# A change to a kernel

A Trainium2 kernel in raw Bass. Each change is traced through the code before it is run; then its result is given, and at the end why.

## The inputs

From the reference program:

~~~python
kernel_name = 'mk_xattn_ffn_d2_seqx_r8_a2c2e6'
~~~

The reference program's inputs, by name, type and shape:

~~~text
x: float32 [4, 256, 128]
ctx_1024: float32 [4, 256, 128]
mask_BxSxS2_ik1: int32 [4, 256, 256]
L0_xattn_wq: float32 [128, 128]
L0_xattn_bq: float32 [128]
L0_xattn_wk: float32 [128, 128]
L0_xattn_bk: float32 [128]
L0_xattn_wv: float32 [128, 128]
L0_xattn_bv: float32 [128]
L0_xattn_wo: float32 [128, 128]
L0_xattn_bo: float32 [128]
L0_xattn_pos_bias: float32 [256, 256]
L0_xattn_gamma: float32 [128]
L0_xattn_beta: float32 [128]
L0_xattn_w1: float32 [128, 512]
L0_xattn_b1: float32 [512]
L0_xattn_w2: float32 [512, 128]
L0_xattn_b2: float32 [128]
L0_ffn_w_gate: float32 [512, 128]
L0_ffn_w_up: float32 [512, 128]
L0_ffn_w_down: float32 [128, 512]
L1_xattn_Wq: float32 [128, 128]
L1_xattn_bq: float32 [128]
L1_xattn_Wk: float32 [128, 128]
L1_xattn_bk: float32 [128]
L1_xattn_Wv: float32 [128, 128]
L1_xattn_bv: float32 [128]
L1_xattn_Wo: float32 [128, 128]
L1_xattn_bo: float32 [128]
L1_ffn_w_red: float32 [128, 16]
L1_ffn_wg: float32 [8, 16]
L1_ffn_W1: float32 [8, 128, 256]
L1_ffn_b1: float32 [8, 256]
L1_ffn_W2: float32 [8, 256, 128]
L1_ffn_b2: float32 [8, 128]
~~~

## The kernel

This version passes the check below. Parts that the changes do not touch are left out, as marked.

~~~python
from contextlib import ExitStack
import concourse.bass as bass
import numpy as np
from concourse import mybir
F32, F16, BF16 = mybir.dt.float32, mybir.dt.float16, mybir.dt.bfloat16
I32, U32 = mybir.dt.int32, mybir.dt.uint32
ACT = mybir.ActivationFunctionType
ALU = mybir.AluOpType
AX = mybir.AxisListType
P = 128
B, T, D = 4, 256, 128
TILES = T // P
# ... lines 13 to 18 left out
QUADS = NH // 4
# ... lines 20 to 22 left out
MAGIC = 12582912.0
BIG = 61440.0
# ... lines 25 to 31 left out
SEG = {}
NW = 0
for _name, _n in SEGS:
    SEG[_name] = (NW, NW + _n)
# ... lines 36 to 42 left out
NBC = NB // P
LO_ROW = 32
CSEGS = [("ident", P), ("esel", NBC), ("lo_b", 1), ("iota", 2 * NE), ("lo_q", 1), ("lo_k", 1), ("lo_2", 1), ("lo_16", 1), ("sel", P),
         ("band", 2 * T), ("cols", 3), ("wredT", P), ("wgT", NE)]
CSEG = {}
# ... lines 48 to 51 left out
LN_IN, LN_A, LN_OUT, LN_FFN, LN_ATT, LN_MOE = range(6)
NLN = 6
SEL_ROW = 32
R_IN, R_A, R_ATT = range(3)
# ... lines 56 to 58 left out
def nth(stage, b):
    return stage * B + b + 1
# ... lines 61 to 89 left out
def build_program(nc, x, ctx_rows, ctx_cols, mask, consts, pos, gamma, beta, bias, kbias, mbias, ffw, weights, out):
    scope = ExitStack()
    with scope:
        def sb(name, shape, dt=F32):
            return scope.enter_context(nc.sbuf_tensor(name, shape, dt))
        sig = {n: scope.enter_context(nc.semaphore(n)) for n in SIGNALS}
        ps = scope.enter_context(nc.psum_tensor("ps", [P, 8, 512], F32))
        x_in = sb("x_in", [P, B, TILES, D])
# ... lines 98 to 100 left out
        beta_b = sb("beta_b", [P, D])
        brow16 = sb("brow16", [P, P], F16)
        esel = sb("esel", [P, NBC], F16)
        kb16 = sb("kb16", [P, QUADS * P], F16)
# ... lines 105 to 108 left out
        bias_in = sb("bias_in", [2 * LO_ROW, P])
        bias_h = sb("bias_h", [2 * LO_ROW, P], F16)
# ... lines 111 to 113 left out
        w16 = sb("w16", [P, 2, NW], F16)
        ffw16 = sb("ffw16", [P, 3, HID], F16)
        ident = cst[:, CSEG["ident"][0]:CSEG["ident"][1]]
        id16 = sb("id16", [P, P], F16)
        idbig = sb("idbig", [P, P], BF16)
# ... lines 119 to 126 left out
        def c(name, rows=P):
            a, b_ = CSEG[name]
            return cst[0:rows, a:b_]
        def wf32(name):
            a, b_ = SEG[name]
            if name in ("m1", "m2"):
                return stage[:, :] if name == "m1" else stage2[:, :]
            return wf[:, HID + a:HID + b_]
# ... lines 135 to 164 left out
        posmax = sb("posmax", [P, TILES])
        ewT = sb("ewT", [P, 2, TILES, T], F16)
# ... lines 167 to 185 left out
        posw = y_mem[:, 0:TILES * T].rearrange("p (t n) -> p t n", t=TILES)
        ew = y_mem[:, TILES * T:2 * TILES * T].rearrange("p (t n) -> p t n", t=TILES)
# ... lines 188 to 194 left out
        th = sb("th", [P, B, TILES, D])
        half = B * TILES * 2 * D
        eb = eb_oT[:, 0:half].rearrange("p (b t n) -> p b t n", b=B, t=TILES)
# ... lines 198 to 204 left out
        eb16 = hid_xm[:, 0:2 * half].rearrange("p (a b t n) -> p a b t n", a=2, b=B, t=TILES)
# ... lines 206 to 214 left out
        rden = sb("rden", [P, B, TILES, D])
        y = sb("y", [P, B, TILES, D])
        xb, x1, x2 = x_in, emb, y
        attn, y0, x3, nb, res = th, rden, xb, ctx_in, ctx_in
        ind = rden[:, :, :, :].rearrange("p b t n -> p (b t n)").bitcast(BF16).rearrange("p (b t n) -> p b t n", b=B, t=TILES)
        cnt = th[:, :, :, :].rearrange("p b t n -> p (b t n)")
# ... lines 221 to 241 left out
        ohT = sb("ohT", [P, B, T], F16)
        picksum = sb("picksum", [P, 2, D])
        def bank(b, k):
            return ps[:, 2 * b + k, :]
        def score_bank(u):
            return ps[:, u % 2, :]
        def tail_bank(b):
            return ps[:, 7 if b < B - 1 else 6, :]
        def pair(b):
            return ps[:, 2 * b:2 * b + 2, :]
        block = scope.enter_context(nc.Block())
        @block.sync
        def _(sp):
# ... lines 255 to 262 stand in the diff
            sp.dma_start(beta_b[:, :], beta.partition_broadcast(P)).then_inc(sig["l_gb"], 16)
            for name in ("w1", "w2"):
                a, z = SEG[name]
                sp.dma_start(wf32(name), weights[:, a:z]).then_inc(sig["l_" + name], 16)
            sp.dma_start(kb_in[:, :], kbias).then_inc(sig["l_mbias"], 16)
            sp.dma_start(mbias_in[:, :], mbias).then_inc(sig["l_mbias"], 16)
            sp.dma_start(ctxT_in, ctx_cols).then_inc(sig["l_ctxT"], 16)
            for name in ("wk", "wv", "wq", "wo1", "m1", "m2"):
                a, z = SEG[name]
                sp.dma_start(wf32(name), weights[:, a:z]).then_inc(sig["l_" + name], 16)
            sp.wait_ge(sig["qkv_lo"], 1)
            sp.wait_ge(sig["w_lo"], 1)
            sp.wait_ge(sig["w_lo_pool"], 2)
            sp.dma_start(mask_in, mask).then_inc(sig["l_mask"], 16)
            for b in range(B):
                sp.wait_ge(sig["y_out"], TILES * (b + 1))
                sp.dma_start(out[b], res[:, b]).then_inc(sig["l_out"], 16)
            sp.wait_ge(sig["l_out"], 16 * B)
        @block.gpsimd
        def _(pool):
# ... lines 283 to 286 left out
            nc.gpsimd.memset(all_masked[:, 0:1], -(T - 1) * BIG)
            nc.gpsimd.memset(all_masked[:, 1:2], -(T - 1) * 4 * BIG)
            nc.gpsimd.memset(roots[:, :], 0.5).then_inc(sig["ones_ready"], 1)
# ... lines 290 to 294 left out
            def rstd_of(ln, b):
                pool.wait_ge(sig["ln_moments"], nth_norm(ln, b))
                if ln in NMR_TURN:
                    nc.gpsimd.tensor_scalar(nmean[:, ln, b, :], moments[:, ln, b, :, 0], -1.0, 0.0, ALU.mult, ALU.add)
                nc.gpsimd.tensor_scalar(vareps[:, ln, b, :], moments[:, ln, b, :, 1], EPS, 1.0, ALU.add,
                                        ALU.mult).then_inc(sig["ln_vareps"], 1)
                pool.wait_ge(sig["ln_vareps"], nth_norm(ln, b))
                nc.gpsimd.tensor_tensor(rstd[:, ln, b, :], vareps[:, ln, b, :], halfs[:, 0:TILES],
                                        ALU.pow).then_inc(sig["ln_rstd"], 1)
            def rows_shift(ln, b):
                pool.wait_ge(sig["ln_rstd"], nth_norm(ln, b))
                nc.gpsimd.tensor_tensor(nmr[:, ln, b, :], nmean[:, ln, b, :], rstd[:, ln, b, :], ALU.mult)\
                    .then_inc(sig["ln_nmr"], 1)
            def split_lo(name, n):
                a, z = SEG[name]
                pool.wait_ge(sig["w_hi"], n)
                nc.gpsimd.tensor_tensor(w16[:, 1, a:z], wf32(name), w16[:, 0, a:z], ALU.subtract)\
                    .then_inc(sig["w_lo_pool"], 1)
            def split_lo_quarter(name, n, quarter):
                a, z = SEG[name]
                step = (z - a) // 4
                cols = slice(quarter * step, (quarter + 1) * step)
                pool.wait_ge(sig["w_hi"], n)
                nc.gpsimd.tensor_tensor(w16[:, 1, a:z][:, cols], wf32(name)[:, cols], w16[:, 0, a:z][:, cols], ALU.subtract)\
# ... lines 319 to 349 stand in the diff
            split_lo("wo1", 8)
            pool.wait_ge(sig["ffw_c"], 1)
            nc.gpsimd.tensor_scalar(ffw16[:, :, :].rearrange("p k n -> p (k n)"), ffw_in[:, :, :].rearrange("p k n -> p (k n)"),
                                    -MAGIC, 1.0, ALU.add, ALU.mult).then_inc(sig["ffw_ready"], 1)
            pool.wait_ge(sig["ctxT_hi"], 1)
            nc.gpsimd.tensor_tensor(ctxT[:, 1], ctxT_in, ctxT[:, 0], ALU.subtract).then_inc(sig["ctxT_ready"], 1)
            for first in range(0, B, 2):
                for b in (first, first + 1):
                    rstd_of(LN_OUT, b)
                for b in (first, first + 1):
                    rstd_of(LN_FFN, b)
                    rows_shift(LN_FFN, b)
            pool.wait_ge(sig["gscale"], 1)
# ... lines 363 to 368 left out
            nc.gpsimd.tensor_scalar(resmask[:, :, :, :].rearrange("p a t n -> p (a t n)"),
                                    ind[:, :, :, :].rearrange("p a t n -> p (a t n)"), -4 * BIG, 0.0, ALU.mult, ALU.add)\
                .then_inc(sig["resmask"], 1)
            pool.wait_ge(sig["resmask"], 1)
            for b in range(B):
                ins = nc.gpsimd.tensor_tensor(resmask[:, b], resmask[:, b], colmask[:, b].unsqueeze(1).to_broadcast(
                    [P, TILES, T]), ALU.add)
            ins.then_inc(sig["resmask"], 1)
            for b in range(B):
                pool.wait_ge(sig["ascale"], nth(1, b))
                nc.gpsimd.tensor_scalar(g[:, b, 0], g[:, b, 0], amax[:, b, 3, 0:1], MAGIC, ALU.mult, ALU.add)\
# ... lines 380 to 382 left out
            for b in range(B):
                rstd_of(LN_ATT, b)
            def router_part(step):
# ... lines 386 to 395 left out
                if step == 4:
                    nc.gpsimd.tensor_scalar(router16[:, 0], router[:, :], 1.0, 0.0, ALU.mult, ALU.add)\
                        .then_inc(sig["router_step"], 1)
                if step == 5:
                    nc.gpsimd.tensor_tensor(router16[:, 1], router[:, :], router16[:, 0], ALU.subtract)\
                        .then_inc(sig["router_ready"], 1)
            def shift_rows(n):
# ... lines 403 to 406 left out
                for t in range(TILES):
                    ins = nc.gpsimd.tensor_scalar(
                        spread[:, n % 2, t].rearrange("p (g r) -> p g r", g=4)[:, :, 28:32],
                        mx[:, b, 4 * quad:4 * quad + 4, t:t + 1].to_broadcast([P, 4, 4]),
                        -1.0 / (4 * BIG), 0.0, ALU.mult, ALU.add)
                ins.then_inc(sig["spread"], 1)
            def separated_keys(n):
# ... lines 414 to 417 left out
                for k in range(4):
                    part = slice(32 * k, 32 * k + 32)
                    ins = nc.gpsimd.tensor_scalar(kz[part, n % KRING, k], ka[part, b, quad], 1.0, 0.0, ALU.mult, ALU.add)
# ... lines 421 to 428 left out
            for n in range(B * QUADS):
                if n in POOL_ROOTS:
                    rstd_of(LN_MOE, POOL_ROOTS.index(n))
# ... lines 432 to 444 left out
                    split_lo_quarter("m2", 10, M2_AT.index(n))
            for b in range(len(POOL_ROOTS), B):
                rstd_of(LN_MOE, b)
                rows_shift(LN_MOE, b)
        @block.scalar
        def _(act):
            nc_act = nc.scalar.activation
            act.dma_start(ctx_in[:, 0], ctx_rows[:, 0]).then_inc(sig["l_c0"], 16)
            act.dma_start(bias_in[:, :], bias).then_inc(sig["l_bias"], 16)
            act.dma_start(cst[:, 0:CSEG["iota"][0]], consts[:, 0:CSEG["iota"][0]]).then_inc(sig["l_id"], 16)
            for b in range(1, B):
                act.dma_start(ctx_in[:, b], ctx_rows[:, b]).then_inc(sig[f"l_c{b}"], 16)
            def split_hi(name):
# ... lines 458 to 486 stand in the diff
            for name in ("w1", "w2", "wk", "wv", "wq", "wo1"):
                split_hi(name)
            for b in range(B):
                act.wait_ge(sig["turned"], nth(T_Y, b))
                nc_act(colsY[:, 0, b], bank(b, 1)[:, 0:T], ACT.Copy).then_inc(sig["cols_hi"], 1)
            def act_rows(ln, b, src):
                act.wait_ge(sig["ln_nmr"], NMR_TURN[ln] * B + b + 1)
                for t in range(TILES):
                    ins = nc_act(rows[:, b, t], src(t), ACT.Identity, scale=rstd[:, ln, b, t:t + 1],
                                 bias=nmr[:, ln, b, t:t + 1])
                ins.then_inc(sig["rows_act"], 1)
            for b in range(B):
                act.wait_ge(sig["turned"], nth(T_A, b))
                nc_act(a32[:, b], bank(b, 1)[:, 0:T], ACT.Identity, scale=gamma_col, bias=beta_col)
                nc_act(colsN[:, 0, b], bank(b, 1)[:, 0:T], ACT.Identity, scale=gamma_col, bias=beta_col)\
                    .then_inc(sig["cols_hi"], 1)
            act.wait_ge(sig["l_ctxT"], 16)
            nc_act(ctxT[:, 0], ctxT_in, ACT.Copy).then_inc(sig["ctxT_hi"], 1)
            split_hi("m1")
            for b in range(B):
                act.wait_ge(sig["hid_mm"], b + 1)
                nc_act(hid16[:, 0, b], pair(b), ACT.Relu).then_inc(sig["hid_hi"], 1)
            act.wait_ge(sig["count_mm"], 1)
            act.wait_ge(sig["ones_ready"], 1)
            act.wait_ge(sig["cols_zero"], 2)
            for a in range(2):
                cols = slice(2 * a, 2 * a + 2)
                nc_act(ones_cols[SEL_ROW:SEL_ROW + 1, cols].rearrange("p b n -> p (b n)"), bank(a, 1)[SEL_ROW:SEL_ROW + 1],
                       ACT.Relu, scale=BIG, bias=all_masked[SEL_ROW:SEL_ROW + 1, 0:1])
                nc_act(colmask[:, cols].rearrange("p b n -> p (b n)"), bank(a, 1), ACT.Relu, scale=4 * BIG,
                       bias=all_masked[:, 1:2], accum_out=mask_sums[:, 2 * a:2 * a + 1])
                ins = nc_act(cnt[:, a * 2 * T:(a + 1) * 2 * T], bank(a, 1), ACT.Copy, accum_out=mask_sums[:, 2 * a + 1:2 * a + 2])
            ins.then_inc(sig["colmask"], 1)
            nc_act(silu_junk[:, :], all_masked[:, 0:1], ACT.Silu)
            def key_hi(b, half_no):
                act.wait_ge(sig["kproj"], half_no * B + b + 1)
                nc_act(kh[:, b].rearrange("p h n -> p (h n)"), bank(b, 1), ACT.Copy).then_inc(sig["ka_hi"], 1)
            for b in range(B):
                act.wait_ge(sig["vproj"], b + 1)
                for t in range(TILES):
                    ins = nc_act(va[:, b, t, :, 0:DK],
                                 bank(b, 1)[:, t * D:(t + 1) * D].rearrange("p (h k) -> p h k", h=NH), ACT.Copy)
                ins.then_inc(sig["va_ready"], 1)
            def round_rows(b):
                act.wait_ge(sig["ascale"], nth(0, b))
                for t in range(TILES):
                    ins = nc_act(rows[:, b, t], rows[:, b, t], ACT.Copy, scale=amax[:, b, 1, t:t + 1], bias=MAGIC)
# ... lines 534 to 542 left out
            for b in range(B):
                act.wait_ge(sig["turned"], nth(T_QUANT, b))
                nc_act(qT[:, b], bank(b, 0)[:, 0:T], ACT.Copy, bias=-MAGIC).then_inc(sig["q1T_ready"], 1)
            def round_gated(b):
                act.wait_ge(sig["ascale"], nth(1, b))
                nc_act(g[:, b, 1], g[:, b, 1], ACT.Copy, scale=amax[:, b, 3, 1:2], bias=MAGIC).then_inc(sig["q2_act"], 1)
            for u, (b, t) in enumerate(GU_ORDER):
# ... lines 550 to 553 left out
                nc_act(silu[:, b], bank(b, 0), ACT.Silu, scale=fac[:, b, 0, t:t + 1]).then_inc(sig["silu"], 1)
# ... lines 555 to 558 left out
            for b in range(B):
                act.wait_ge(sig["q2T_mm"], b + 1)
                nc_act(gT[:, b].rearrange("p t c n -> p (t c n)"), pair(b).rearrange("p a n -> p (a n)"), ACT.Copy,
                       bias=-MAGIC).then_inc(sig["q2T_ready"], 1)
            split_hi("m2")
# ... lines 564 to 566 left out
            for b in range(B):
                act.wait_ge(sig["turned"], nth(T_QUERY, b))
                nc_act(colsA[:, 0, b], bank(b, 0)[:, 0:T], ACT.Copy).then_inc(sig["cols_hi"], 1)
# ... lines 570 to 580 left out
            def tail_act(b, step):
                tb = tail_bank(b)
                if step == 2:
                    act.wait_ge(sig["turned"], nth_of_tail(T_TAIL, b, False))
                    nc_act(colsY[:, 0, b], tb[:, 0:T], ACT.Copy).then_inc(sig["cols_hi"], 1)
                if step == 4:
                    act.wait_ge(sig["turned"], nth_of_tail(T_TAIL, b, True))
                    nc_act(colsN[:, 0, b], tb[:, 0:T], ACT.Copy).then_inc(sig["cols_hi"], 1)
                if step == 6:
                    act.wait_ge(sig["topix"], b + 1)
                    for t in range(TILES):
                        ins = nc_act(ejunk[:, b, t], logits[:, b, t], ACT.Exp, bias=ntop[:, b, t:t + 1],
# ... lines 593 to 595 left out
                    nc_act(ohT[0:2 * NE, b], tb[0:2 * NE, 0:T], ACT.Copy).then_inc(sig["ohT"], 1)
            def shifted_query(n):
# ... lines 598 to 600 left out
                nc_act(qb[:, n % 2], ps[:, 6, 0:T], ACT.Copy).then_inc(sig["qb"], 1)
            shifted_query(0)
            def onehot_copy(b, half):
# ... lines 604 to 606 left out
                nc_act(oh[:, b % 2, 4 * half:4 * half + 4].rearrange("p e n -> p (e n)"),
                       pair(ONEHOT_PAIRS[b]).rearrange("p a n -> p (a n)"), ACT.Copy).then_inc(sig["oh"], 1)
            for n in range(B * QUADS):
                for k in range(4):
# ... lines 611 to 616 left out
                    nc_act(pt[:, head % PRING].rearrange("p t n -> p (t n)"), ps[:, 2 + head % 2, :], ACT.Exp,
# ... lines 618 to 627 left out
            def gelu(b):
                act.wait_ge(sig["moe_h"], b + 1)
                nc_act(gelu32[:, b].rearrange("p c n -> p (c n)"), bank(b, 0), ACT.Gelu).then_inc(sig["gelu"], 1)
                act.wait_ge(sig["gelu"], b + 1)
                nc_act(gelu16[:, 0, b], gelu32[:, b], ACT.Copy).then_inc(sig["gelu_hi"], 1)
# ... lines 633 to 647 left out
        def _(dve):
# ... lines 649 to 656 left out
                    ins = V.bn_aggr(moments[:, ln, b, t], stats[:, ln, b, t])
                ins.then_inc(sig["ln_moments"], 1)
            def ln_rows(ln, b, src):
                dve.wait_ge(sig["ln_rstd"], nth_norm(ln, b))
                for t in range(TILES):
                    ins = V.tensor_scalar(rows[:, b, t], src(t), moments[:, ln, b, t, 0:1], rstd[:, ln, b, t:t + 1],
                                          ALU.subtract, ALU.mult)
                ins.then_inc(sig["rows_ready"], 1)
            def lo_part(dst, src, hi, done):
                V.tensor_tensor(dst, src, hi, ALU.subtract).then_inc(sig[done], 1)
            def split_lo(name, n):
                a, z = SEG[name]
                dve.wait_ge(sig["w_hi"], n)
# ... lines 670 to 681 stand in the diff
                ln_moments(LN_IN, b)
            def input_centred(b):
                dve.wait_ge(sig["ln_moments"], nth_norm(LN_IN, b))
                for t in range(TILES):
                    ins = V.tensor_scalar(rows[:, b, t], x_in[:, b, t], moments[:, LN_IN, b, t, 0:1], None, ALU.subtract)
                ins.then_inc(sig["rows_ready"], 1)
            def embedded(b):
                dve.wait_ge(sig["rows_ready"], nth(R_IN, b))
                dve.wait_ge(sig["ln_rstd"], nth_norm(LN_IN, b))
                dve.wait_ge(sig[f"l_c{b}"], 16)
                for t in range(TILES):
# ... lines 693 to 724 stand in the diff
                V.tensor_scalar(kmx[:, b, 1:2], kmx[:, b, 0:1], bk_col, -1.0, ALU.add, ALU.mult)\
# ... lines 726 to 752 stand in the diff
            for b in range(B):
                dve.wait_ge(sig["attn_mm"], b + 1)
                ln_stats(LN_A, b, lambda t: bank(b, 0)[:, t * D:(t + 1) * D])
                ln_moments(LN_A, b)
            for b in range(B):
                ln_rows(LN_A, b, lambda t: bank(b, 0)[:, t * D:(t + 1) * D])
            for b in range(B):
                dve.wait_ge(sig["cols_hi"], nth(C_A, b))
                lo_part(colsN[:, 1, b], a32[:, b], colsN[:, 0, b], "cols_ready")
            dve.wait_ge(sig["mbias_hi"], 1)
            V.scalar_tensor_tensor(kb16[0:2, :], kb_h[:, :], c("lo_2", 2), kb_in[:, :], ALU.mult, ALU.add)\
                .then_inc(sig["mbias_ready"], 1)
            dve.wait_ge(sig["mbias_hi"], 2)
            dve.wait_ge(sig["cols_zero"], 2)
            V.scalar_tensor_tensor(mbias16[0:2 * NE, :], mbias_h[:, :], c("lo_16", 2 * NE), mbias_in[:, :], ALU.mult, ALU.add)\
# ... lines 768 to 775 left out
            for b in range(B):
                dve.wait_ge(sig["hid_hi"], b + 1)
                V.scalar_tensor_tensor(hid16[:, 1, b].rearrange("p c n -> p (c n)"), pair(b).rearrange("p a n -> p (a n)"),
                                       0.0, hid16[:, 0, b].rearrange("p c n -> p (c n)"), ALU.max, ALU.subtract)\
                    .then_inc(sig["hid_ready"], 1)
            for first in range(0, B, 2):
# ... lines 782 to 786 left out
                for b in two:
                    dve.wait_ge(sig["xb"], b + 1)
                    dve.wait_ge(sig["ln_moments"], nth_norm(LN_OUT, b))
                    for t in range(TILES):
                        ins = V.scalar_tensor_tensor(nb[:, b, t], bank(b, 0)[:, t * D:(t + 1) * D],
                                                     moments[:, LN_OUT, b, t, 0:1], gamma_b[:, :], ALU.subtract, ALU.mult)
                    ins.then_inc(sig["nb"], 1)
                for b in two:
                    dve.wait_ge(sig["nb"], b + 1)
                    dve.wait_ge(sig["ln_rstd"], nth_norm(LN_OUT, b))
                    for t in range(TILES):
                        ins = V.scalar_tensor_tensor(x1[:, b, t], nb[:, b, t], rstd[:, LN_OUT, b, t:t + 1], xb[:, b, t],
                                                     ALU.mult, ALU.add)
# ... lines 800 to 805 left out
            def key_lo(b, half_no):
                dve.wait_ge(sig["ka_hi"], half_no * B + b + 1)
                V.scalar_tensor_tensor(ka[:, b, 2 * half_no:2 * half_no + 2].rearrange("p h n -> p (h n)"),
                                       kh[:, b].rearrange("p h n -> p (h n)"), c("lo_k"), bank(b, 1), ALU.mult, ALU.add)\
                    .then_inc(sig["ka_ready"], 1)
            def quant_scale(b, row):
# ... lines 812 to 814 left out
                dve.wait_ge(sig["amaxc"], nth(row // 2, b))
                V.reciprocal(amax[:, b, row + 1, :], amax[:, b, row, :]).then_inc(sig["ascale"], 1)
            for b in range(B):
                dve.wait_ge(sig["rows_act"], nth(NMR_TURN[LN_FFN], b))
                V.tensor_reduce(amax[:, b, 0, :], rows[:, b], AX.X, ALU.max, apply_absolute_value=True)\
# ... lines 820 to 825 left out
            V.tensor_tensor(fac[:, :, 0:2, :], amax[:, :, 0:1, :].to_broadcast([P, B, 2, TILES]),
                            mean[:, 0:2].unsqueeze(1).unsqueeze(3).to_broadcast([P, B, 2, TILES]), ALU.mult)\
                .then_inc(sig["gscale"], 1)
            def gate_max(u):
                b, t = GU_ORDER[u]
                dve.wait_ge(sig["g"], u + 1)
                V.tensor_reduce(amax[:, b, 2, t:t + 1], g[:, b, t], AX.X, ALU.max, apply_absolute_value=True)\
# ... lines 833 to 849 left out
            V.tensor_tensor(flag_f[:, 0:2], mask_sums[0:1, 0:2], mask_sums[0:1, 2:4], ALU.add).then_inc(sig["flag_ready"], 1)
# ... lines 851 to 875 left out
            for b in range(B):
                if b > 1:
                    key_lo(b, 1)
                dve.wait_ge(sig["cols_hi"], nth(C_QUERY, b))
# ... lines 880 to 885 left out
            def head_max(n, i):
# ... lines 887 to 890 left out
                V.tensor_reduce(mx[:, b, head:head + 2, t], score_bank(4 * n + i).rearrange("p (h n) -> p h n", h=2),
                                AX.X, ALU.max).then_inc(sig["smax"], 1)
# ... lines 893 to 901 left out
            def tail_dve(b, step):
                tb = tail_bank(b)
                if step < TILES:
                    heads = tb.rearrange("p (h r) -> p h r", h=NH)
                    dve.wait_ge(sig["oR_mm"], TILES * b + step + 1)
                    V.reciprocal(oden[:, b, step], heads[:, :, DK]).then_inc(sig["oden"], 1)
# ... lines 908 to 914 left out
                if step == 3:
                    dve.wait_ge(sig["wo1_mm"], b + 1)
                    V.tensor_tensor(x3[:, b].rearrange("p t n -> p (t n)"), tb[:, 0:T],
                                    x2[:, b].rearrange("p t n -> p (t n)"), ALU.add).then_inc(sig["x3"], 1)
# ... lines 919 to 960 left out
            def gates(b):
                dve.wait_ge(sig["expsum"], b + 1)
                V.reciprocal(score[:, b], esum[:, b]).then_inc(sig["score"], 1)
# ... lines 964 to 968 left out
            def gelu_lo(b):
                dve.wait_ge(sig["gelu_hi"], b + 1)
                lo_part(gelu16[:, 1, b], gelu32[:, b], gelu16[:, 0, b], "gelu_ready")
                for t in range(TILES):
                    ins = V.scalar_tensor_tensor(y0[:, b, t], bank(b, 1)[:, t * D:(t + 1) * D], score[:, b, t:t + 1],
                                                 x3[:, b, t], ALU.mult, ALU.add)
                ins.then_inc(sig["y0"], 1)
            def pick(u):
# ... lines 977 to 982 left out
                V.tensor_tensor(picked[:, u % 2], pair(pair_of).rearrange("p a (e n) -> p (a e) n", n=D),
                                wsel[:, b, t].unsqueeze(2).to_broadcast([P, NE, D]), ALU.mult)\
# ... lines 985 to 988 left out
                V.tensor_reduce(picksum[:, u % 2], picked[:, u % 2].rearrange("p e n -> p n e"), AX.X, ALU.add)\
# ... lines 990 to 992 left out
                V.tensor_tensor(res[:, b, t], picksum[:, u % 2], y0[:, b, t], ALU.add).then_inc(sig["y_out"], 1)
# ... lines 994 to 1015 left out
            for u in range(3, B * TILES):
                pick(u)
        @block.tensor
        def _(pe):
            def mm(dst, lhsT, rhs, start, stop):
                return nc.tensor.matmul(dst, lhsT, rhs, start=start, stop=stop, skip_group_check=True)
            def product(dst, lhsT, rhs, start=True, stop=True):
                for n, (i, j) in enumerate(PASSES):
                    ins = mm(dst, lhsT(i), rhs(j), start and n == 0, stop and n == len(PASSES) - 1)
                return ins
            def transposed(dst, src):
                return nc.tensor.transpose(dst, src, ident)
            def row_bias(dst, name, k=0, stop=True):
                return mm(dst, chosen(name, k, P), brow16[:, :], False, stop)
# ... lines 1030 to 1052 stand in the diff
                    tok = slice(t * P, (t + 1) * P)
                    dst = bank(b, 1)[:, t * D:(t + 1) * D]
                    product(dst, lambda i: colsA[:, i, b, tok], lambda j: w("qkv", j)[:, 2 * D:3 * D], stop=False)
                    ins = row_bias(dst, "qkv", 2)
                ins.then_inc(sig["kT_mm"], 1)
                for t in range(TILES):
                    tok = slice(t * P, (t + 1) * P)
                    dst = bank(b, 0)[:, t * 2 * D:(t + 1) * 2 * D]
                    product(dst, lambda i: colsA[:, i, b, tok], lambda j: w("qkv", j)[:, 0:2 * D], start=t == 0,
# ... lines 1062 to 1086 stand in the diff
                    ins = transposed(bank(b, 1)[:, t * P:(t + 1) * P], y[:, b, t])
                ins.then_inc(sig["turned"], 1)
            pe.wait_ge(sig["w_lo"], 1)
            pe.wait_ge(sig["id_ready"], 1)
            for b in range(B):
                pe.wait_ge(sig["cols_ready"], nth(C_Y, b))
                for t in range(TILES):
                    tok = slice(t * P, (t + 1) * P)
                    dst = bank(b, 0)[:, t * D:(t + 1) * D]
                    product(dst, lambda i: colsY[:, i, b, tok], lambda j: w("wo", j), stop=False)
                    mm(dst, colsA[:, 0, b, tok], id16[:, :], False, False)
                    mm(dst, colsA[:, 1, b, tok], id16[:, :], False, False)
                    ins = row_bias(dst, "bo")
                ins.then_inc(sig["attn_mm"], 1)
            for b in range(B):
                pe.wait_ge(sig["rows_ready"], nth(R_A, b))
# ... lines 1103 to 1106 left out
            for b in range(B):
                pe.wait_ge(sig["cols_ready"], nth(C_A, b))
                for k in range(HC):
                    dst = bank(b, k // 2)[:, (k % 2) * T:(k % 2 + 1) * T]
                    product(dst, lambda i: w("w1", i)[:, k * P:(k + 1) * P], lambda j: colsN[:, j, b], stop=False)
# ... lines 1112 to 1114 left out
            for b in range(B):
                pe.wait_ge(sig["hid_ready"], b + 1)
                for t in range(TILES):
                    tok = slice(t * P, (t + 1) * P)
                    dst = bank(b, 0)[:, t * D:(t + 1) * D]
                    for k in range(HC):
                        product(dst, lambda i: hid16[:, i, b, k, tok], lambda j: w("w2", j)[:, k * D:(k + 1) * D],
                                start=k == 0, stop=False)
                    mm(dst, colsN[:, 0, b, tok], id16[:, :], False, False)
                    mm(dst, colsN[:, 1, b, tok], id16[:, :], False, False)
# ... lines 1125 to 1133 left out
            def keys(b, half_no):
                for i in range(2):
                    k = 2 * half_no + i
                    dst = bank(b, 1)[:, i * T:(i + 1) * T]
                    product(dst, lambda i: w("wk", i)[:, k * P:(k + 1) * P], lambda j: ctxT[:, j, b], stop=False)
                    ins = mm(dst, kb16[:, k * P:(k + 1) * P], ones_cols[:, b], False, True)
# ... lines 1140 to 1144 left out
            for b in range(B):
                for t in range(TILES):
                    tok = slice(t * P, (t + 1) * P)
                    dst = bank(b, 1)[:, t * D:(t + 1) * D]
                    product(dst, lambda i: ctxT[:, i, b, tok], lambda j: w("wv", j), stop=False)
# ... lines 1150 to 1160 left out
            for u, (b, t) in enumerate(GU_ORDER):
                tok = slice(t * P, (t + 1) * P)
# ... lines 1163 to 1168 left out
                mm(bank(b, 1), qT[:, b, tok], ffw16[:, 1], True, True).then_inc(sig["gu_mm"], 1)
# ... lines 1170 to 1187 left out
            for b in range(B):
                pe.wait_ge(sig["rows_ready"], nth(R_ATT, b))
# ... lines 1190 to 1194 left out
            def queries(b):
                pe.wait_ge(sig["cols_ready"], nth(C_QUERY, b))
# ... lines 1197 to 1217 left out
            def shift(n):
# ... lines 1219 to 1224 left out
                mm(ps[:, 6, 0:T], id16[:, :], qa[:, b, quad], False, True).then_inc(sig["shift_mm"], 1)
            def shifted_scores(n, k, masked):
# ... lines 1227 to 1232 left out
                for t in range(TILES):
                    tok = slice(t * P, (t + 1) * P)
# ... lines 1235 to 1253 left out
            def tail_step(b, step):
# ... lines 1255 to 1271 left out
                if step == 3:
                    pe.wait_ge(sig["w_lo_pool"], 6)
                    pe.wait_ge(sig["cols_ready"], nth_of_tail(C_TAIL, b, False))
                    for t in range(TILES):
                        tok = slice(t * P, (t + 1) * P)
# ... lines 1277 to 1280 left out
                if step == 4:
                    pe.wait_ge(sig["rows_act"], nth(NMR_TURN[LN_MOE], b))
# ... lines 1283 to 1285 left out
                if step == 5:
                    pe.wait_ge(sig["router_ready"], 1)
                    pe.wait_ge(sig["cols_ready"], nth_of_tail(C_TAIL, b, True))
                    for t in range(TILES):
                        tok = slice(t * P, (t + 1) * P)
# ... lines 1291 to 1362 left out
            def outputs(u):
                b, t = divmod(u, TILES)
                tok = slice(t * P, (t + 1) * P)
# ... lines 1366 to 1407 left out
def kernel(x, ctx_1024, mask_BxSxS2_ik1, L0_xattn_wq, L0_xattn_bq, L0_xattn_wk, L0_xattn_bk, L0_xattn_wv, L0_xattn_bv,
# ... lines 1409 to 1424 left out
    pos = np.ascontiguousarray(np.asarray(L0_xattn_pos_bias).reshape(TILES, P, T).transpose(1, 0, 2))
# ... lines 1426 to 1446 left out
    bias = np.concatenate([
# ... lines 1448 to 1452 left out
    bias = np.zeros((2 * LO_ROW, P), np.float32)
# ... lines 1454 to 1478 left out
~~~

## The check

Each version is built for the chip and then run in the instruction-level simulator with its race detector on. The run must end, and the outputs must be finite and agree with the reference within bounds. A version can fail by a data race, a semaphore race, a deadlock, NaN or inf, wrong values, a read of memory that it has not written, or a refusal by the build. The simulator fills memory that was never written with NaN and refuses most reads of bytes that still belong to an earlier tile.

## Change 1, to the kernel above

~~~diff
--- before.py
+++ after.py
@@ -255,8 +255,8 @@
             for b in range(B):
                 sp.dma_start(x_in[:, b], x[b]).then_inc(sig[f"l_x{b}"], 16)
             sp.dma_start(wf32("qkv"), weights[:, SEG["qkv"][0]:SEG["qkv"][1]]).then_inc(sig["l_qkv"], 16)
+            sp.dma_start(posw[:, :, :], pos).then_inc(sig["l_pos"], 16)
             sp.dma_start(cst[:, CSEG["iota"][0]:], consts[:, CSEG["iota"][0]:]).then_inc(sig["l_cst"], 16)
-            sp.dma_start(posw[:, :, :], pos).then_inc(sig["l_pos"], 16)
             sp.dma_start(wf32("wo"), weights[:, SEG["wo"][0]:SEG["wo"][1]]).then_inc(sig["l_wo"], 16)
             sp.dma_start(ffw_in[:, :, :], ffw).then_inc(sig["l_ffw"], 16)
             sp.dma_start(gamma_b[:, :], gamma.partition_broadcast(P)).then_inc(sig["l_gb"], 16)
@@ -319,31 +319,31 @@
                     .then_inc(sig["w_lo_pool"], 1)
             for b in range(B):
                 rstd_of(LN_IN, b)
-            pool.wait_ge(sig["w_hi"], 1)
-            a, z = SEG["qkv"]
-            nc.gpsimd.tensor_tensor(w16[:, 1, a:z], wf32("qkv"), w16[:, 0, a:z], ALU.subtract).then_inc(sig["qkv_lo"], 1)
-            pool.wait_ge(sig["l_pos"], 16)
             pool.wait_ge(sig["l_cst"], 16)
-            nc.gpsimd.tensor_tensor(posw[:, :, :], posw[:, :, :], c("band").rearrange("p (a n) -> p a n", a=TILES),
-                                    ALU.mult).then_inc(sig["pos_masked"], 1)
             nc.gpsimd.tensor_tensor(wgsq[:, :], c("wgT", NG), c("wgT", NG), ALU.mult).then_inc(sig["wgsq"], 1)
-            pool.wait_ge(sig["l_gb"], 32)
-            pool.wait_ge(sig["rows_ready"], nth(R_IN, B - 1))
-            for b in range(B):
-                for t in range(TILES):
-                    ins = nc.gpsimd.tensor_tensor(xb[:, b, t], x_in[:, b, t], beta_b[:, :], ALU.add)
-                ins.then_inc(sig["xb"], 1)
+            for b in range(B):
+                pool.wait_ge(sig["eb_hi"], b + 1)
+                nc.gpsimd.tensor_tensor(eb16[:, 1, b], eb[:, b], eb16[:, 0, b], ALU.subtract).then_inc(sig["eb_lo"], 1)
+            a, z = SEG["wo"]
+            pool.wait_ge(sig["w_hi"], 2)
+            nc.gpsimd.tensor_tensor(w16[:, 1, a:z], wf32("wo"), w16[:, 0, a:z], ALU.subtract).then_inc(sig["w_lo"], 1)
+            split_lo("w1", 3)
+            split_lo("w2", 4)
+            for b in range(B):
+                pool.wait_ge(sig["ysig"], b + 1)
+                nc.gpsimd.tensor_tensor(y[:, b], th[:, b], rden[:, b], ALU.mult).then_inc(sig["y"], 1)
+            for b in range(B):
+                rstd_of(LN_A, b)
             pool.wait_ge(sig["ffscale"], 1)
             for k in range(3):
                 ins = nc.gpsimd.tensor_scalar(ffw_in[:, k], ffw_in[:, k], wscale[:, k:k + 1], MAGIC, ALU.mult, ALU.add)
             ins.then_inc(sig["ffw_r"], 1)
-            split_lo("w1", 3)
-            split_lo("w2", 4)
-            for b in range(B):
-                pool.wait_ge(sig["ysig"], b + 1)
-                nc.gpsimd.tensor_tensor(y[:, b], th[:, b], rden[:, b], ALU.mult).then_inc(sig["y"], 1)
-            for b in range(B):
-                rstd_of(LN_A, b)
+            pool.wait_ge(sig["l_gb"], 32)
+            pool.wait_ge(sig["rows_ready"], nth(R_IN, B - 1))
+            for b in range(B):
+                for t in range(TILES):
+                    ins = nc.gpsimd.tensor_tensor(xb[:, b, t], x_in[:, b, t], beta_b[:, :], ALU.add)
+                ins.then_inc(sig["xb"], 1)
             split_lo("wk", 5)
             split_lo("wv", 6)
             split_lo("wq", 7)
@@ -458,29 +458,44 @@
                 a, z = SEG[name]
                 act.wait_ge(sig["l_" + name], 16)
                 nc_act(w16[:, 0, a:z], wf32(name), ACT.Copy).then_inc(sig["w_hi"], 1)
-            split_hi("qkv")
-            for b in range(B):
+            def embedded_hi(b):
                 act.wait_ge(sig["turned"], nth(T_EMB, b))
                 nc_act(colsA[:, 0, b], bank(b, 0)[:, 0:T], ACT.Copy).then_inc(sig["cols_hi"], 1)
-            act.wait_ge(sig["pos_max"], 1)
-            for t in range(TILES):
-                nc_act(ew[:, t], posw[:, t], ACT.Exp, bias=posmax[:, t:t + 1]).then_inc(sig["ew_done"], 1)
-            act.wait_ge(sig["ewT_mm"], 1)
-            nc_act(ewT[:, 0], bank(3, 1).rearrange("p (a n) -> p a n", a=TILES), ACT.Copy).then_inc(sig["ewT_hi"], 1)
-            split_hi("wo")
-            act.wait_ge(sig["l_ffw"], 16)
-            for k in range(3):
+            def weight_sum(k):
                 if k:
                     act.wait_ge(sig["absum"], k)
                 nc_act(junk[:, :], ffw_in[:, k], ACT.Abs, accum_out=absum[:, k:k + 1]).then_inc(sig["absum"], 1)
-            for b in range(B):
+            def exponentials(b):
                 act.wait_ge(sig["kshift"], b + 1)
                 qk = bank(b, 0).rearrange("p (t n) -> p t n", t=TILES)
                 nc_act(th[:, b], qk[:, :, 0:D], ACT.Tanh, scale=0.5)
                 nc_act(eb[:, b, :, D:2 * D], qk[:, :, D:2 * D], ACT.Exp).then_inc(sig["ek"], 1)
-            for b in range(B):
+            def exponentials_hi(b):
                 act.wait_ge(sig["ekv"], b + 1)
                 nc_act(eb16[:, 0, b], eb[:, b], ACT.Copy).then_inc(sig["eb_hi"], 1)
+            split_hi("qkv")
+            embedded_hi(0)
+            embedded_hi(1)
+            act.wait_ge(sig["pos_max"], 1)
+            for t in range(TILES):
+                nc_act(ew[:, t], posw[:, t], ACT.Exp, bias=posmax[:, t:t + 1]).then_inc(sig["ew_done"], 1)
+            embedded_hi(2)
+            act.wait_ge(sig["ewT_mm"], 1)
+            nc_act(ewT[:, 0], bank(3, 1).rearrange("p (a n) -> p a n", a=TILES), ACT.Copy).then_inc(sig["ewT_hi"], 1)
+            embedded_hi(3)
+            act.wait_ge(sig["l_ffw"], 16)
+            weight_sum(0)
+            exponentials(0)
+            weight_sum(1)
+            exponentials(1)
+            exponentials_hi(0)
+            exponentials(2)
+            exponentials_hi(1)
+            exponentials(3)
+            exponentials_hi(2)
+            exponentials_hi(3)
+            weight_sum(2)
+            split_hi("wo")
             act.wait_ge(sig["l_mbias"], 32)
             nc_act(kb_h[:, :], kb_in[:, :], ACT.Copy).then_inc(sig["mbias_hi"], 1)
             nc_act(mbias_h[:, :], mbias_in[:, :], ACT.Copy).then_inc(sig["mbias_hi"], 1)
@@ -670,12 +685,14 @@
                 lo_part(w16[:, 1, a:z], wf32(name), w16[:, 0, a:z], "w_lo")
             V.memset(brow16[:, :].bitcast(F32), 0.0)
             V.memset(kb16[:, :].bitcast(F32), 0.0).then_inc(sig["bias_split"], 1)
-            dve.wait_ge(sig["l_bias"], 16)
-            V.tensor_copy(bias_h[:, :], bias_in[:, :]).then_inc(sig["bias_split"], 1)
-            dve.wait_ge(sig["l_id"], 16)
-            V.tensor_copy(esel[:, :], c("esel"))
-            dve.wait_ge(sig["bias_split"], 2)
-            V.scalar_tensor_tensor(brow16[0:2 * LO_ROW, :], bias_h[:, :], c("lo_b", 2 * LO_ROW), bias_in[:, :], ALU.mult, ALU.add)                .then_inc(sig["bias_split"], 1)
+            def biases():
+                dve.wait_ge(sig["l_bias"], 16)
+                V.tensor_copy(bias_h[:, :], bias_in[:, :]).then_inc(sig["bias_split"], 1)
+                dve.wait_ge(sig["l_id"], 16)
+                V.tensor_copy(esel[:, :], c("esel"))
+                dve.wait_ge(sig["bias_split"], 2)
+                V.scalar_tensor_tensor(brow16[0:2 * LO_ROW, :], bias_h[:, :], c("lo_b", 2 * LO_ROW), bias_in[:, :], ALU.mult,
+                                       ALU.add).then_inc(sig["bias_split"], 1)
             def input_stats(b):
                 dve.wait_ge(sig[f"l_x{b}"], 16)
                 ln_stats(LN_IN, b, lambda t: x_in[:, b, t])
@@ -693,32 +710,10 @@
                     ins = V.scalar_tensor_tensor(emb[:, b, t], rows[:, b, t], rstd[:, LN_IN, b, t:t + 1], ctx_in[:, b, t],
                                                  ALU.mult, ALU.add)
                 ins.then_inc(sig["emb"], 1)
-            input_stats(0)
-            input_stats(1)
-            input_centred(0)
-            input_centred(1)
-            embedded(0)
-            input_stats(2)
-            input_centred(2)
-            embedded(1)
-            input_stats(3)
-            input_centred(3)
-            embedded(2)
-            embedded(3)
-            for b in range(B):
+            def embedded_lo(b):
                 dve.wait_ge(sig["cols_hi"], nth(C_EMB, b))
                 lo_part(colsA[:, 1, b], bank(b, 0)[:, 0:T], colsA[:, 0, b], "cols_ready")
-            dve.wait_ge(sig["l_cst"], 16)
-            V.tensor_copy(id16[:, :], ident)
-            V.tensor_scalar(idbig[:, :], ident, BIG, None, ALU.mult)
-            V.tensor_copy(kb16[SEL_ROW:SEL_ROW + 1, :].rearrange("p (k n) -> p k n", k=QUADS),
-                          c("sel")[SEL_ROW:SEL_ROW + 1].unsqueeze(1).to_broadcast([1, QUADS, P])).then_inc(sig["id_ready"], 1)
-            dve.wait_ge(sig["pos_masked"], 1)
-            V.tensor_reduce(posmax[:, :], posw[:, :, :], AX.X, ALU.max, negate=True).then_inc(sig["pos_max"], 1)
-            for b in range(B):
-                if b == 2:
-                    dve.wait_ge(sig["ewT_hi"], 1)
-                    lo_part(ewT[:, 1], bank(3, 1).rearrange("p (a n) -> p a n", a=TILES), ewT[:, 0], "ewT_ready")
+            def key_shift(b):
                 dve.wait_ge(sig["kT_mm"], b + 1)
                 V.tensor_reduce(kmx[:, b, 0:1], bank(b, 1)[:, T:2 * T], AX.X, ALU.max).then_inc(sig["kmax"], 1)
                 dve.wait_ge(sig["kmax"], b + 1)
@@ -726,27 +721,67 @@
                     .then_inc(sig["kmaxb"], 1)
                 dve.wait_ge(sig["kmaxb"], b + 1)
                 V.tensor_scalar(kdiag[:, b], ident, kmx[:, b, 1:2], None, ALU.mult).then_inc(sig["kdiag"], 1)
-            split_lo("wo", 2)
+            def exponential_values(b):
+                dve.wait_ge(sig["ek"], b + 1)
+                V.scalar_tensor_tensor(eb[:, b, :, 0:D], eb[:, b, :, D:2 * D], 0.5,
+                                       bank(b, 1)[:, 0:2 * D].rearrange("p (t n) -> p t n", t=TILES), ALU.mult, ALU.mult)\
+                    .then_inc(sig["ekv"], 1)
+            def quotient(b):
+                nd = bank(b, 0).rearrange("p (t n) -> p t n", t=TILES)
+                dve.wait_ge(sig["numden"], b + 1)
+                V.reciprocal(rden[:, b], nd[:, :, D:2 * D])
+                V.scalar_tensor_tensor(th[:, b], th[:, b], 1.0, nd[:, :, 0:D], ALU.add, ALU.mult)\
+                    .then_inc(sig["ysig"], 1)
+            input_stats(0)
+            input_centred(0)
+            input_stats(1)
+            input_centred(1)
+            embedded(0)
+            a, z = SEG["qkv"]
+            dve.wait_ge(sig["w_hi"], 1)
+            lo_part(w16[:, 1, a:z], wf32("qkv"), w16[:, 0, a:z], "qkv_lo")
+            embedded(1)
+            biases()
+            embedded_lo(0)
+            dve.wait_ge(sig["l_pos"], 16)
+            dve.wait_ge(sig["l_cst"], 16)
+            V.tensor_tensor(posw[:, :, :], posw[:, :, :], c("band").rearrange("p (a n) -> p a n", a=TILES), ALU.mult)\
+                .then_inc(sig["pos_masked"], 1)
+            dve.wait_ge(sig["pos_masked"], 1)
+            V.tensor_reduce(posmax[:, :], posw[:, :, :], AX.X, ALU.max, negate=True).then_inc(sig["pos_max"], 1)
+            input_stats(2)
+            input_centred(2)
+            embedded_lo(1)
+            embedded(2)
+            input_stats(3)
+            input_centred(3)
+            embedded(3)
+            embedded_lo(2)
+            key_shift(0)
+            dve.wait_ge(sig["ewT_hi"], 1)
+            lo_part(ewT[:, 1], bank(3, 1).rearrange("p (a n) -> p a n", a=TILES), ewT[:, 0], "ewT_ready")
+            embedded_lo(3)
+            key_shift(1)
+            V.tensor_copy(id16[:, :], ident)
+            V.tensor_scalar(idbig[:, :], ident, BIG, None, ALU.mult)
+            V.tensor_copy(kb16[SEL_ROW:SEL_ROW + 1, :].rearrange("p (k n) -> p k n", k=QUADS),
+                          c("sel")[SEL_ROW:SEL_ROW + 1].unsqueeze(1).to_broadcast([1, QUADS, P])).then_inc(sig["id_ready"], 1)
+            exponential_values(0)
+            key_shift(2)
+            exponential_values(1)
+            key_shift(3)
+            exponential_values(2)
+            quotient(0)
+            exponential_values(3)
+            quotient(1)
+            quotient(2)
+            quotient(3)
             dve.wait_ge(sig["means_ready"], 1)
             V.tensor_copy(wnorm[:, 0:2], bank(3, 1)[:, T + NE:T + 3 * NE].rearrange("p (a n) -> p a n", a=2))
             V.tensor_scalar(mean[:, :], bank(3, 1)[:, T:T + 3], 1.0 / (HID * D), 1e-5, ALU.mult, ALU.max)\
                 .then_inc(sig["meanc"], 1)
             dve.wait_ge(sig["meanc"], 1)
             V.reciprocal(wscale[:, :], mean[:, :]).then_inc(sig["ffscale"], 1)
-            for b in range(B):
-                dve.wait_ge(sig["ek"], b + 1)
-                V.scalar_tensor_tensor(eb[:, b, :, 0:D], eb[:, b, :, D:2 * D], 0.5,
-                                       bank(b, 1)[:, 0:2 * D].rearrange("p (t n) -> p t n", t=TILES), ALU.mult, ALU.mult)\
-                    .then_inc(sig["ekv"], 1)
-            for b in range(B):
-                dve.wait_ge(sig["eb_hi"], b + 1)
-                lo_part(eb16[:, 1, b], eb[:, b], eb16[:, 0, b], "eb_lo")
-            for b in range(B):
-                nd = bank(b, 0).rearrange("p (t n) -> p t n", t=TILES)
-                dve.wait_ge(sig["numden"], b + 1)
-                V.reciprocal(rden[:, b], nd[:, :, D:2 * D])
-                V.scalar_tensor_tensor(th[:, b], th[:, b], 1.0, nd[:, :, 0:D], ALU.add, ALU.mult)\
-                    .then_inc(sig["ysig"], 1)
             for b in range(B):
                 dve.wait_ge(sig["cols_hi"], nth(C_Y, b))
                 lo_part(colsY[:, 1, b], bank(b, 1)[:, 0:T], colsY[:, 0, b], "cols_ready")
@@ -1030,23 +1065,12 @@
             def column_bias(dst, name, k):
                 return mm(dst, brow16[:, :], chosen(name, k, T), False, True)
             pe.wait_ge(sig["l_id"], 16)
-            for b in range(B):
+            def embedded_turned(b):
                 pe.wait_ge(sig["emb"], b + 1)
                 for t in range(TILES):
                     ins = transposed(bank(b, 0)[:, t * P:(t + 1) * P], emb[:, b, t])
                 ins.then_inc(sig["turned"], 1)
-            pe.wait_ge(sig["qkv_lo"], 1)
-            pe.wait_ge(sig["bias_split"], 3)
-            pe.wait_ge(sig["ones_ready"], 1)
-            for b in range(B):
-                if b == B - 2:
-                    pe.wait_ge(sig["ew_done"], TILES)
-                    for j in range(TILES):
-                        for t in range(TILES):
-                            ins = transposed(bank(3, 1)[:, j * T + t * P:j * T + (t + 1) * P], ew[:, t, j * P:(j + 1) * P])
-                    ins.then_inc(sig["ewT_mm"], 1)
-                if b == B - 1:
-                    pe.wait_ge(sig["ewT_ready"], 1)
+            def projections(b):
                 pe.wait_ge(sig["cols_ready"], nth(C_EMB, b))
                 product(bank(b, 1)[:, T:2 * T], lambda i: w("qkv", i)[:, D:2 * D], lambda j: colsA[:, j, b])
                 for t in range(TILES):
@@ -1062,25 +1086,49 @@
                             stop=False)
                     row_bias(dst[:, 0:D], "qkv", 0, False)
                     row_bias(dst[:, D:2 * D], "qkv", 1, False)
-            for b in range(B):
+            def keys_shifted(b):
                 pe.wait_ge(sig["kdiag"], b + 1)
                 for t in range(TILES):
                     ins = mm(bank(b, 0)[:, t * 2 * D + D:(t + 1) * 2 * D], ones32[:, :], kdiag[:, b], False, True)
                 ins.then_inc(sig["kshift"], 1)
+            def weighted_sums(b):
+                pe.wait_ge(sig["eb_lo"], b + 1)
+                for t in range(TILES):
+                    tok = slice(t * P, (t + 1) * P)
+                    for j in range(TILES):
+                        ins = product(bank(b, 0)[:, t * 2 * D:(t + 1) * 2 * D], lambda i: ewT[:, i, j, tok],
+                                      lambda k: eb16[:, k, b, j], start=j == 0, stop=j == TILES - 1)
+                ins.then_inc(sig["numden"], 1)
+            embedded_turned(0)
+            embedded_turned(1)
+            pe.wait_ge(sig["qkv_lo"], 1)
+            pe.wait_ge(sig["bias_split"], 3)
+            pe.wait_ge(sig["ones_ready"], 1)
+            projections(0)
+            embedded_turned(2)
+            pe.wait_ge(sig["ew_done"], TILES)
+            for j in range(TILES):
+                for t in range(TILES):
+                    ins = transposed(bank(3, 1)[:, j * T + t * P:j * T + (t + 1) * P], ew[:, t, j * P:(j + 1) * P])
+            ins.then_inc(sig["ewT_mm"], 1)
+            projections(1)
+            embedded_turned(3)
+            keys_shifted(0)
+            projections(2)
+            keys_shifted(1)
+            pe.wait_ge(sig["ewT_ready"], 1)
+            projections(3)
+            keys_shifted(2)
+            weighted_sums(0)
+            keys_shifted(3)
+            weighted_sums(1)
+            weighted_sums(2)
+            weighted_sums(3)
             pe.wait_ge(sig["absum"], 3)
             pe.wait_ge(sig["wgsq"], 1)
             mm(bank(3, 1)[:, T + NE:T + 2 * NE], c("wredT", NG), c("wgT", NG), True, True)
             mm(bank(3, 1)[:, T + 2 * NE:T + 3 * NE], ones32[0:NG, :], wgsq[:, :], True, True)
             mm(bank(3, 1)[:, T:T + 3], ones32[:, :], absum[:, :], True, True).then_inc(sig["means_ready"], 1)
-            pe.wait_ge(sig["ewT_ready"], 1)
-            for b in range(B):
-                pe.wait_ge(sig["eb_lo"], b + 1)
-                for t in range(TILES):
-                    tok = slice(t * P, (t + 1) * P)
-                    for j in range(TILES):
-                        ins = product(bank(b, 0)[:, t * 2 * D:(t + 1) * 2 * D], lambda i: ewT[:, i, j, tok],
-                                      lambda k: eb16[:, k, b, j], start=j == 0, stop=j == TILES - 1)
-                ins.then_inc(sig["numden"], 1)
             for b in range(B):
                 pe.wait_ge(sig["y"], b + 1)
                 for t in range(TILES):
~~~

### Trace

1. Hunks in order.
   - SP: `pos` load moves ahead of the `cst` tail (`l_pos`, `l_cst`).
   - Pool: the qkv low part and the `posw` mask leave. The `eb16` low part (`eb_lo`) and the wo low part (`w_lo`) arrive. w1/w2, `y` and `rstd_of(LN_A)` now precede the `ffscale` wait and `xb`.
   - ACT: `embedded_hi`, `exponentials`, `exponentials_hi` and `weight_sum` are interleaved; `split_hi("wo")` and `weight_sum(2)` come last.
   - DVE: `biases`, the qkv low part, the posw mask, `key_shift`, `exponential_values` and `quotient` are interleaved. The means block (`wnorm`, `mean`, `wscale`) moves behind `quotient(3)`.
   - PE: turned, projections, keys_shifted and weighted_sums are interleaved; the means matmuls move behind `weighted_sums(3)`.

2. Semaphore owners. `qkv_lo` is now raised once, by DVE after `w_hi` ≥ 1. `w_lo` is raised once, by Pool after `w_hi` ≥ 2. ACT raises `w_hi` for qkv (1), wo (2), then w1 (3) and w2 (4), so the counts 1 to 4 used by DVE and Pool name the right segments. `cols_hi` goes 1..4 through `embedded_hi(0..3)`, in batch order, and `cols_ready` likewise through `embedded_lo(0..3)`. `eb_lo` is raised only by Pool. No wait has two possible sources here.

3. Can the start deadlock? DVE issues stats/centred 0 and 1, `embedded(0)`, the qkv low part, `embedded(1)` and `biases`; PE turns 0 and 1 (`turned`=2). ACT gives `cols_hi`=2 and waits `pos_max`. DVE `embedded_lo(0)` needs `cols_hi` 1, then masks and reduces posw, raising `pos_max`. Pool's four `rstd_of(LN_IN)` need only DVE moments. PE `projections(0)` needs `cols_ready` 1, `qkv_lo` and `bias_split` 3, all reached. This part runs.

4. Middle. DVE `embedded_lo(1)`, `embedded(2)`; PE turns 2, waits `ew_done` 2, writes ewT into bank 7. ACT `embedded_hi(2)`, `ewT_hi`. DVE `embedded(3)`, `embedded_lo(2)`, `key_shift(0)` (`kT_mm` 1), ewT low part. PE `projections(1)`, turn 3; ACT `embedded_hi(3)`; DVE `embedded_lo(3)`, `key_shift(1)`. PE `keys_shifted(0)`, `projections(2)`, `keys_shifted(1)`, then `ewT_ready`, `projections(3)`. Bank 7 holds ewT until both readers finish, which `ewT_ready` proves because that DVE op first waits `ewT_hi`.

5. Last trips. ACT `exponentials(0)`, `(1)`, then `exponentials_hi(0)` waits `ekv` 1. DVE `exponential_values(0)` waits `ek` 1. PE `weighted_sums(0)` waits `eb_lo` 1, for which Pool needs only `eb_hi` 1. `keys_shifted(3)` needs `kdiag` 4, which sits behind `exponential_values(1)` and `ek` 2. ACT `exponentials(3)` waits `kshift` 4. DVE `quotient(0)` waits `numden` 1, already possible. No cycle appears.

6. PSUM in that stretch. Does `weighted_sums(b)` overwrite bank(b,0) under a reader? `eb_lo` follows `eb_hi`, `ekv` and `ek`; `ek` is raised behind the ACT reads of bank(b,0), so the bank is free. `projections(b)` overwrites bank(b,0) after `cols_ready`, which follows ACT's and DVE's reads. For accumulation, t=1 of `weighted_sums` starts a group only when t=0's group is complete, so clearing the bank's bits costs nothing.

7. Operands. The moved `posw` multiply has two SBUF inputs and waits both `l_pos` and `l_cst`; its reduce waits `pos_masked`. `eb16` on Pool is SBUF only. `wredT`, read by PE, is covered by `wgsq`, which Pool raises behind `l_cst`. `kb16`'s `c("sel")` is covered by DVE's earlier `l_cst` wait. `brow16` is rewritten after `bias_split` 2. `ffw_in` is rewritten by Pool after `ffscale`, which follows all three `absum` sums. Names legal, bytes written.

8. The means matmuls on bank(3,1), i.e. bank 7. They follow `weighted_sums(3)`, so `eb_lo` ≥ 4 and hence `ekv` ≥ 4: DVE's last value read from bank 7 is over. Their write is ordered.

9. Who writes bank 7 after the means, and does it await DVE's means reads? The readers are `V.tensor_copy(wnorm[:, 0:2], bank(3, 1)[:, T + NE:T + 3 * NE]...)` and `V.tensor_scalar(mean[:, :], bank(3, 1)[:, T:T + 3], ...)`, waiting only `means_ready` 1, behind `quotient(3)`. The next PE writer is `for b in range(B): pe.wait_ge(sig["y"], b + 1)` followed by `transposed(bank(b, 1)[:, t * P:(t + 1) * P], y[:, b, t])`; for b=3 it writes bank 7, columns 0..255.
   `y` = 4 comes from Pool after `ysig` 4. `ysig` 4 is raised by `quotient(3)`, which DVE issues before the means reads.

10. Does another wait close it? Before the change Pool waited `ffscale` 1 ahead of its y loop, and DVE read the means before any quotient, so `y` implied the reads were finished. Both links are gone: Pool's y loop now sits behind `w_hi` 2, 3, 4, `eb_hi` and `ysig`. The wo, w1 and w2 `w_hi` values come from ACT, whose printed waits before them are loads, `absum` and `ekv`; none depends on the means reads. PE has no wait on `meanc` or `ffscale` before the transposes.
    So PE's transpose into bank 7 and DVE's read of bank 7 are unordered, on all partitions.

11. Do disjoint columns save it? The reads lie at 256 and up, the writes below 256. The Trainium skill's PSUM page says TensorE writing and VectorE reading one bank and quadrant collide even at disjoint columns, and asks for guarding by bank, not address. ACT's `colsY[:, 0, b]` copy of bank(3,1), behind `turned`, is equally unordered against those DVE reads. Pool's multiply gives DVE a likely head start, but that is timing, not a wait.

12. Remaining places. Pool's later `xb` still waits `rows_ready`; `x_in`'s stats precede it. `rstd_of(LN_A)` waits on DVE moments, and DVE reaches LN_A without a printed wait on `ffw_r` or `xb`, so no cycle shows. The aliases of `y_mem` lie in left-out lines.

13. Weighing: no hang, no stale read and no wrong count was found. The single fault is the lost order on bank 7 between the means reads and the b=3 transpose. The forecast is a PSUM bank conflict, reported as a data race; the doubt is whether the detector counts disjoint columns and an order that timing usually favours.

Verdict before the run: it fails with a data race (chance of passing: 17 in 100).

### Result

The version failed with a data race.

~~~text
PsumBankConflict: PSUM bank conflict (core 0): PE WRITE(ps) and the earlier DVE READ(ps) both use PSUM bank 7, partitions 0-31, and nothing orders them: the earlier instruction is DVE instruction #74 and engine PE is only synchronized with DVE instructions through #72.
Prior Instruction I-1196 : DVE TensorScalarPtr out=[dt.float32@mean_set:[[3, 128], [1, 3]]] in=[dt.float32@ps_set+3840:[[4096, 128], [1, 3]], 0.0000152587890625, 0.00001] op0=AluOpType.mult reverse0=False op1=AluOpType.max reverse1=False apply_transpose=False is_tensor_scalar_addr=False is_scalar_tensor_tensor=False is_tensor_tensor_scan=False negate_second_output=False  update:S[meanc]++1
Current Instruction I-2091 :  PE Matmult wait:S[y]>=4 out=[dt.float32@ps_set+3584:[[4096, 128], [1, 128]]] in=[dt.float32@cst_set:[[943, 128], [1, 128]], dt.float32@y_set+768:[[1024, 128], [1, 128]]] start_tensor_calc=True stop_tensor_calc=True is_transpose=True tile_size=(128, 128) tile_position=(0, 0) 
~~~

## Trying a fix

Steps 9 and 10 found this fault. DVE #74, updating `meanc`, is the `mean` read; I-2091 is the b = 3, t = 0 transpose, waiting only `y` ≥ 4. PE's known #72 is `quotient(3)`'s last instruction. PE needs a wait on `meanc`, which also follows `wnorm`'s read.

~~~diff
--- before.py
+++ after.py
@@ -1130,4 +1130,5 @@
             mm(bank(3, 1)[:, T + 2 * NE:T + 3 * NE], ones32[0:NG, :], wgsq[:, :], True, True)
             mm(bank(3, 1)[:, T:T + 3], ones32[:, :], absum[:, :], True, True).then_inc(sig["means_ready"], 1)
+            pe.wait_ge(sig["meanc"], 1)
             for b in range(B):
                 pe.wait_ge(sig["y"], b + 1)
~~~

DVE raises `meanc` from its second means read, issued behind the `wnorm` copy, so both reads precede every later PE write to bank 7. No cycle opens: DVE reaches that read after `numden` 4 and `means_ready` 1, both raised by PE work ahead of the new wait. The wait adds no increment, so counts stay. The remaining risk is a second fault in left-out aliases that the first one hid. Chance of passing: 86 in 100.

The patched version passed the check.

The run confirms that PE's wait on `meanc` closes the bank 7 conflict and that nothing behind it fails this check; the patched version was not run on a chip. It cures the fault. The wait also holds the transposes for b = 0 to 2, which write other banks, so their overlap with the means reads is given up; a wait only at b = 3 was not run. No line of the change is undone.

## Why change 1 failed

The deciding rule, in the message and the Trainium skill's PSUM page, goes by bank and quadrant, so disjoint columns do not help. Before the change, the DVE means block ahead of every quotient and Pool's `ffscale` wait ahead of the `y` loop held the order. On a chip an overlap raises `PSUM_COLLISION` and can corrupt the read; whether timing makes them overlap was not run.

The trace in hindsight. The forecast was right, and steps 9 to 11 decided it. Two statements are false. Step 10 says ACT's "printed waits before them are loads, `absum` and `ekv`", but the printed code also waits on `turned`, `pos_max`, `ewT_mm` and `kshift`. None depends on the means reads, so the conclusion stands. The result settles the closing doubt about disjoint columns. Step 11's second pair, ACT's `colsY` copy of bank 7 against the same reads, is not named by the message; in the patched version it is ordered too, since `turned` for b = 3 follows PE's wait on `meanc`. Step 12 says that the aliases of `y_mem` lie in left-out lines, but two of them, `posw` and `ew`, are printed; the line that allocates `y_mem` and any further alias are left out. The verdict does not rest on them.

To carry over. When a wait on one engine, or a PSUM access itself, is moved past work that signals another engine, list which PSUM accesses the old order covered, and check by bank and quadrant that a semaphore chain still orders each of them against the next access by another engine.
